# A change to a kernel

A Trainium2 kernel in raw Bass. Each change is traced through the code before it is run; then its result is given, and at the end why.

## The inputs

From the reference program:

~~~python
kernel_name = 'mk_adaln_d1_jaxref_r4_91c680'
~~~

The reference program's inputs, by name, type and shape:

~~~text
L0_attn_x: float32 [16, 512, 256]
L0_attn_Wq: float32 [512, 256]
L0_attn_Wkv_down: float32 [64, 256]
L0_attn_Wk_up: float32 [512, 64]
L0_attn_Wv_up: float32 [512, 64]
L0_attn_Wo: float32 [256, 512]
L0_ffn_Wr: float32 [256, 8]
L0_ffn_br: float32 [8]
L0_ffn_W1: float32 [8, 256, 1024]
L0_ffn_b1: float32 [8, 1024]
L0_ffn_W2: float32 [8, 1024, 256]
L0_ffn_b2: float32 [8, 256]
L0_ffn_gamma: float32 [256]
L0_ffn_beta: float32 [256]
L0_ffn_token_mask: int32 [4, 512]
L0_c: float32 [16, 256]
L0_wmod: float32 [256, 1536]
~~~

## The kernel

This version passes the check below. Parts that the changes do not touch are left out, as marked.

~~~python
from contextlib import ExitStack
import concourse.bass as bass
from concourse import mybir
F32, F32R = mybir.dt.float32, mybir.dt.float32r
U32, I32 = mybir.dt.uint32, mybir.dt.int32
ALU, ACT, AX = mybir.AluOpType, mybir.ActivationFunctionType, mybir.AxisListType
P = 128
NB, T, D = 16, 512, 256
H, R = 8, 64
KC = D // P
TC = T // P
NT = NB * T
# ... lines 13 to 17 left out
UNITS = H * TC
RSQRT_SEED, RSQRT_OPS = 0x5F3759DF, 13
class Stream:
    def __init__(self, sem, per, step, base):
        self.sem, self.per, self.step, self.base = sem, per, step, base
    def done(self, ins):
        ins.then_inc(self.sem, self.step)
    def wait(self, eng, b, k):
        value = b * (self.per * self.step) + (k + 1) * self.step + self.base
        if not isinstance(value, int) or value > self.base:
            eng.wait_ge(self.sem, value)
# ... lines 29 to 32 left out
def snap(eng, x):
    return x if isinstance(x, int) else eng.snap(x)
class PairStream:
    def __init__(self, sem, parity):
        self.sem, self.parity = sem, parity
    def done(self, ins):
        ins.then_inc(self.sem, 16)
    def wait(self, eng, b):
        eng.wait_ge(self.sem, b * 8 + (16 - 8 * self.parity))
class Chain:
    def __init__(self, eng, sem):
        self.eng, self.sem, self.n = eng, sem, 0
# ... lines 45 to 52 left out
def rsqrt_and_shift(dve, mv, v, y, t, nmr):
# ... lines 54 to 57 left out
    return [
        lambda: dve.tensor_scalar(v, mv[:, :, 1], EPS, None, ALU.add),
# ... lines 60 to 62 left out
        lambda: dve.scalar_tensor_tensor(out=nmr, in0=mv[:, :, 0], scalar=-1.0, in1=y, op0=ALU.mult, op1=ALU.mult)]
def build_program(nc, ap, out):
    top = ExitStack()
    with top:
        def sb(name, shape, dt=F32, ctx=top):
            return ctx.enter_context(nc.sbuf_tensor(name, shape, dt))
        def sem(name, ctx=top):
            return ctx.enter_context(nc.semaphore(name))
        PS = top.enter_context(nc.psum_tensor("PS", [P, 8, 512], F32))
        h2_dram = nc.dram_tensor("h2_rows", [NT + P, D], F32).ap()
        acc_dram = nc.dram_tensor("acc_rows", [NT + P, D], F32).ap()
        mod_dram = nc.dram_tensor("mod_rows", [NB, 5, D], F32).ap()
        ktab_dram = nc.dram_tensor("key_rows", [NT + P, E], F32).ap()
        m = dict(ktab_dram=ktab_dram, PS=PS, h2_dram=h2_dram, acc_dram=acc_dram, mod_dram=mod_dram)
        m["X1"] = sb("X1", [P, NCH, D])
        m["IDENT"] = sb("IDENT", [P, P])
        m["LOGITS"] = sb("LOGITS", [P, NCH, E])
        with ExitStack() as attn:
            def sba(name, shape, dt=F32):
                return sb(name, shape, dt, attn)
            for k, shape, dt in (
                    ("AH", [P, KC, H * R], F32R), ("AL", [P, KC, H * R], F32R),
# ... lines 85 to 92 stand in the diff
        m["INFO"] = sb("INFO", [1, 4 * E], I32)
        for phase in (route, experts):
            with ExitStack() as tiles:
                phase(nc, ap, m, sem, lambda name, shape, dt=F32: sb(name, shape, dt, tiles))
        with ExitStack() as tiles:
            last_norm(nc, out, m, sem, lambda name, shape, dt=F32: sb(name, shape, dt, tiles))
def setup(nc, ap, m, sem):
    PS, IDENT = m["PS"], m["IDENT"]
    with ExitStack() as ctx:
        def sb(name, shape, dt=F32):
            return ctx.enter_context(nc.sbuf_tensor(name, shape, dt))
        C = sb("C", [NB, D]); SG = sb("SG", [NB, D]); ST = sb("STc", [P, KC, NB])
        WM = sb("WM", [P, KC, 6 * D])
        WQ = sb("WQ", [R, H, D]); WK = sb("WK", [R, H, R]); WV = sb("WV", [R, H, R])
        WO = sb("WO", [P, KC, H * R]); WOT = sb("WOT", [R, H, D]); WD = sb("WD", [R, D])
# ... lines 108 to 114 stand in the diff
        silu_ps = PS[:, 0, 0:KC * NB].rearrange("p (k b) -> p k b", k=KC)
        modt_ps = PS[:, 1, 0:4 * NB].rearrange("p (j b) -> p j b", j=4)
        wdt_ps = PS[:, 2, 0:KC * R].rearrange("p (k r) -> p k r", k=KC)
        with nc.Block() as block:
# ... lines 119 to 124 stand in the diff
                sp.dma_start(WD[:, :], ap["L0_attn_Wkv_down"]).then_inc(s_w, 16)
                sp.dma_start(WQ[:, :, :], ap["L0_attn_Wq"].rearrange("(h d) n -> d h n", h=H)).then_inc(s_w, 16)
                sp.dma_start(WK[:, :, :], ap["L0_attn_Wk_up"].rearrange("(h d) n -> d h n", h=H)).then_inc(s_w, 16)
                sp.dma_start(WV[:, :, :], ap["L0_attn_Wv_up"].rearrange("(h d) n -> d h n", h=H)).then_inc(s_w, 16)
                sp.dma_start(WO[:, :, :], ap["L0_attn_Wo"].rearrange("(k p) n -> p k n", p=P)).then_inc(s_w, 16)
                sp.dma_start(m["WR"][:, :, :], ap["L0_ffn_Wr"].rearrange("(k p) n -> p k n", p=P)).then_inc(s_w, 16)
                sp.dma_start(m["BR"][:, :], ap["L0_ffn_br"].partition_broadcast(P)).then_inc(s_w, 16)
                sp.wait_ge(s_mr, 1)
                sp.dma_start(m["mod_dram"], MR[:, :, :]).then_inc(s_out, 16)
                sp.wait_ge(s_id, 3)
                sp.dma_start(m["h2_dram"][NT:NT + P, :], ZERO[:, :]).then_inc(s_out, 16)
                sp.dma_start(m["acc_dram"][NT:NT + P, :], ZERO[:, :]).then_inc(s_out, 16)
                sp.wait_ge(s_out, 48)
                sp.wait_ge(s_w, 16 * 7)
            @block.gpsimd
            def _(pool):
                pool.memset(IDENT[:, :], 0.0).then_inc(s_id, 1)
                pool.wait_ge(s_id, 1)
# ... lines 143 to 148 stand in the diff
                act.activation(SG[:, :], C[:, :], ACT.Silu).then_inc(s_act, 1)
                act.wait_ge(s_pe, PE_WDT)
                for j in range(2):
                    act.activation(m["DH"][:, :, j * R:(j + 1) * R], wdt_ps, ACT.Copy).then_inc(s_act, 1)
                act.wait_ge(s_pe, PE_A)
                for k in range(KC):
                    act.activation(m["AH"][:, k, :], PS[:, 3 + k, :], ACT.Copy, scale=float(R) ** -0.5).then_inc(s_act, 1)
                act.wait_ge(s_pe, PE_WOT)
# ... lines 157 to 168 stand in the diff
                pe.wait_ge(s_act, SILU)
                for k in range(KC):
                    last = pe.transpose(silu_ps[:, k, :], SG[:, k * P:(k + 1) * P], IDENT[0:NB, 0:NB])
                last.then_inc(s_pe, 1)
                pe.wait_ge(s_dve, 1)
                for j in range(3):
                    for k in range(KC):
                        last = pe.matmul(PS[0:NB, 5 + j, :], ST[:, k, :], WM[:, k, j * 512:(j + 1) * 512],
                                         start=(k == 0), stop=(k == KC - 1))
                last.then_inc(s_pe, 1)
# ... lines 179 to 182 left out
                last.then_inc(s_pe, 1)
                pe.wait_ge(s_w, 16 * 7)
                for k in range(KC):
                    last = pe.transpose(wdt_ps[:, k, :], WD[:, k * P:(k + 1) * P], IDENT[0:R, 0:R])
                last.then_inc(s_pe, 1)
                for k in range(KC):
                    for h in range(H):
                        last = pe.matmul(PS[:, 3 + k, h * R:(h + 1) * R], WQ[:, h, k * P:(k + 1) * P], WK[:, h, :],
                                         start=True, stop=True)
                last.then_inc(s_pe, 1)
                pe.wait_ge(s_dve, MODS_DONE)
                pe.wait_ge(s_act, AH_DONE)
                pe.wait_ge(s_dve, AL_DONE)
                for h in range(H):
                    for k in range(KC):
                        last = pe.transpose(PS[0:R, 4 + h // 2, (h % 2) * D + k * P:(h % 2) * D + (k + 1) * P],
                                            WO[:, k, h * R:(h + 1) * R], IDENT[:, :])
                last.then_inc(s_pe, 1)
                pe.wait_ge(s_act, WOT_DONE)
# ... lines 202 to 208 stand in the diff
                dve.wait_ge(s_pe, PE_SILU_T)
                chain(dve.tensor_copy(ST[:, :, :], silu_ps))
                dve.wait_ge(s_pe, PE_MODT)
                chain(dve.tensor_copy(m["SA"][:, :, :], modt_ps[:, 0:2, :]))
                chain(dve.tensor_scalar(m["CA1"][:, :, :], modt_ps[:, 2:4, :], 1.0, None, ALU.add))
                for j, src in enumerate((PS[0:NB, 6, 0:D], PS[0:NB, 7, D:2 * D])):
                    sign, g = MA[:, j, :], MR[:, 4 * j, :]
                    chain(dve.tensor_scalar(sign, src, 0.0, 2.0, ALU.is_ge, ALU.mult))
# ... lines 217 to 219 left out
                chain(dve.tensor_scalar(MR[:, 1, :], PS[0:NB, 7, 0:D], 1.0, None, ALU.add))
                chain(dve.tensor_copy(MR[:, 2, :], PS[0:NB, 6, D:2 * D]))
                dve.wait_ge(s_act, DH_DONE)
                for j in range(2):
                    chain(dve.tensor_tensor(m["DL"][:, :, j * R:(j + 1) * R], wdt_ps,
                                            m["DH"][:, :, j * R:(j + 1) * R].bitcast(F32), ALU.subtract))
                dve.wait_ge(s_act, AH_DONE)
                for k in range(KC):
                    chain(dve.scalar_tensor_tensor(out=m["AL"][:, k, :], in0=PS[:, 3 + k, :], scalar=float(R) ** -0.5,
                                                   in1=m["AH"][:, k, :].bitcast(F32), op0=ALU.mult,
# ... lines 230 to 237 stand in the diff
def attention(nc, ap, m, sem, sb):
    PS, IDENT, X1, LOGITS = m["PS"], m["IDENT"], m["X1"], m["LOGITS"]
    AH, AL, DH, DL, GH, GL, WR, BR = (m[k] for k in ("AH", "AL", "DH", "DL", "GH", "GL", "WR", "BR"))
# ... lines 241 to 249 stand in the diff
    XF = sb("XF", [P, 2, T])
    XH, XL = sb("XH", [P, H // 2, T], F32R), sb("XL", [P, H // 2, T], F32R)
    XN1, LTF, H2 = sb("XN1", [P, TC, D]), sb("LTF", [P, T]), sb("H2", [P, TC, D])
    TR = sb("TR", [P, KC * T])
    NF = TR[:, :].rearrange("p (k n) -> p k n", k=KC)
    H2T = TR[:, :].rearrange("p (c k n) -> p c k n", c=TC, k=KC)
    YT, GATE = sb("YT", [P, 2, D]), sb("GATE", [P, 16])
    norm = [dict(s6=sb(f"s6_{j}", [P, TC, 6]), mv=sb(f"mv_{j}", [P, TC, 2]), v=sb(f"v_{j}", [P, TC]),
                 y=sb(f"y_{j}", [P, TC]), t=sb(f"t_{j}", [P, TC]), nmr=sb(f"nmr_{j}", [P, TC])) for j in range(2)]
    streams = []
    def S(name, per, step=1, base=1):
        streams.append(Stream(sem(name), per, step, base))
        return streams[-1]
    s_st, s_mx, s_pv = S("st", UNITS), S("mx", UNITS), S("pv", UNITS)
    s_mt, s_q, s_proj, s_n1t, s_lat, s_vt, s_h2t, s_lg = (
        S("mt", H), S("q", 4), S("proj", TC), S("n1t", KC), S("lat", 1), S("vt", 1), S("h2t", TC), S("lg", 1))
    s_exp, s_qhi, s_latc, s_vhi, s_nf = S("exp", 2 * UNITS), S("qhi", 16), S("latc", 3), S("vhi", 1), S("nf", KC)
    s_xn1, s_xn2, s_h2c, s_xhi = S("xn1", TC), S("xn2", TC), S("h2c", TC), S("xhi", H // 2)
    s_mred, s_mrow, s_x, s_qlo, s_nhl, s_klo, s_vlo = (
        S("mred", UNITS), S("mrow", H), S("x", 4 * H), S("qlo", 8), S("nhl", 2 * KC), S("klo", 1), S("vlo", 1))
    s_y, s_x1, s_lgc, s_xlo = S("y", TC), S("x1", TC), S("lgc", 1), S("xlo", H // 2)
# ... lines 271 to 280 stand in the diff
        return PS[:, 2 + n % 2, :]
    def pv_bank(h):
        return PS[:, 4 + h % 2, :]
    AHEAD = 10
    JOBS = {3: [("mrow", 2, 0)], 5: [("n1t", 0, 1)], 6: [("proj", 0, -1)], 7: [("mrow", 3, 0)], 8: [("proj", 1, -1)],
            9: [("n1t", 1, 1)], 10: [("proj", 2, -1)], 11: [("mrow", 4, 0)], 12: [("proj", 3, -1)],
            13: [("lat", 0, 1)], 15: [("mrow", 5, 0)], 16: [("q", 0, 1)], 17: [("vt", 0, 1)], 19: [("mrow", 6, 0)],
            20: [("q", 1, 1)], 22: [("h2t", 0, -1)], 23: [("mrow", 7, 0), ("q", 2, 1)], 25: [("h2t", 1, -1)],
            26: [("h2t", 2, -1)], 27: [("mrow", 0, 1)], 28: [("h2t", 3, -1)], 29: [("lg", 0, -1)],
            31: [("mrow", 1, 1), ("q", 3, 1)]}
    ORDER = [j for n in range(UNITS) for j in JOBS.get(n, [])]
    LAG = {"mrow": 1, "proj": 1, "q": 2, "n1t": 1, "lat": 2, "vt": 1, "lg": 1, "h2t": 0}
# ... lines 293 to 297 left out
    FREED = {"mrow": (s_mrow, 1), "proj": (s_y, 1), "q": (s_qlo, 2), "n1t": (s_nf, 1), "lat": (s_klo, 1),
# ... lines 299 to 301 left out
    def exists(b):
        return not isinstance(b, int) or 0 <= b < NB
    def job_bank(job):
        return PS[:, 6 + banks[job], :]
    def wait_job_bank(eng, b, job):
        at = ORDER.index(job) - 1
        while True:
            kind, idx, off = ORDER[at % len(ORDER)]
            bb = b + at // len(ORDER) + off
            if isinstance(bb, int) and bb < 0 and at < -len(ORDER):
                return
            if banks[kind, idx, off] == banks[job] and exists(bb):
                stream, each = FREED[kind]
                stream.wait(eng, bb, idx * each + each - 1)
# ... lines 316 to 319 left out
    def batches(eng, body, looped=NB - 4):
# ... lines 321 to 324 left out
                body(i * 2 + (1 + j), (1 + j) % 2)
        for b in range(1 + looped, NB + 1):
            body(b, b % 2)
    with nc.Block() as block:
        @block.sync
        def _(sp):
            def load_x(b, par, row):
# ... lines 332 to 342 stand in the diff
                for n in range(UNITS):
                    if n % 4 == 3:
                        tb, h = unit(b, n + 5)
                        h = h // TC
                        if exists(tb):
                            s_mrow.wait(sp, tb, h)
                            s_mdma.done(sp.dma_start(Q2[R:R + 1, h, :].bitcast(F32), MROW[:, h % 2, :].bitcast(F32)))
                    if n == 31 and exists(b):
                        row = snap(sp, b + 0)
                        s_gbb.wait(sp, b - 1, TC - 1)
                        sp.dma_start(MODB[:, :, :], m["mod_dram"][bass.ds(row, 1), 0:4, :].rearrange("a j n -> (a j) n").partition_broadcast(P)
                                     ).then_inc(s_modin[par].sem, 16)
# ... lines 355 to 364 stand in the diff
                    tb, u = unit(b, n + 1)
                    if exists(tb):
                        s_exp.wait(pool, tb, 2 * u + 1)
                        s_pv.wait(pool, tb, u - 4)
                        s_plo.done(pool.tensor_tensor(PL[:, u % 4, :], PF[:, u % 2, :], PH[:, u % 4, :].bitcast(F32),
                                                      ALU.subtract))
                    pb, pp = b - 1, 1 - par
                    if exists(pb):
# ... lines 373 to 380 left out
                        if 26 <= n < 30:
                            c = n - 26
                            x = X1[:, bass.ds(pb * TC + c, 1), :].rearrange("p c n -> p (c n)")
# ... lines 384 to 386 left out
        def _(act):
            def body(b, par):
                for n in range(UNITS):
                    tb, u = unit(b, n + 1)
                    if exists(tb):
                        s_st.wait(act, tb, u)
                        s_pv.wait(act, tb, u - 4)
                        s_exp.done(act.activation(PH[:, u % 4, :], st_bank(u), ACT.Exp))
                        s_plo.wait(act, tb, u - 2)
                        s_exp.done(act.activation(PF[:, u % 2, :], st_bank(u), ACT.Exp))
                    for job in JOBS.get(n, []):
                        kind, idx, off = job
                        jb = b + off
                        if not exists(jb):
# ... lines 401 to 407 stand in the diff
                                for half in range(2):
                                    s_qhi.done(act.activation(Q1[half * R:(half + 1) * R, 2 * idx + odd, :],
                                                              bank[odd * R:(odd + 1) * R, :], ACT.Copy))
                        elif kind == "lat":
# ... lines 412 to 420 stand in the diff
                            s_vhi.done(act.activation(V1[:, jp, :, 0:R],
                                                      bank.rearrange("p (c r) -> p c r", c=TC)[:, :, 0:R], ACT.Copy))
                        elif kind == "n1t":
                            s_n1t.wait(act, jb, idx)
                            s_nhl.wait(act, jb - 1, 2 * idx + 1)
                            s_lg.wait(act, jb - 3, 0)
                            s_nf.done(act.activation(NF[:, idx, :], bank, ACT.Identity,
                                                     bias=m["SA"][:, idx, bass.ds(jb, 1)], scale=m["CA1"][:, idx, bass.ds(jb, 1)]))
                        elif kind == "h2t":
                            s_h2t.wait(act, jb, idx)
                            s_lg.wait(act, jb - 1, 0)
                            if exists(jb + 2):
                                s_nhl.wait(act, jb + 2, 2 * KC - 1)
                            s_h2c.done(act.activation(H2T[:, idx, :, :], bank[:, 0:D].rearrange("p (k n) -> p k n", k=KC),
                                                      ACT.Copy))
                    if n == 30 and exists(b - 1):
                        row = snap(act, (b - 1) * T)
                        s_hadd.wait(act, b - 1, TC - 1)
                        for dram in (m["h2_dram"], m["acc_dram"]):
                            rows = dram[bass.ds(row, T), :].rearrange("(c p) n -> p c n", p=P)
                            s_h2out.done(act.dma_start(rows, H2[:, :, :]))
                    if n < 4 and exists(b + 1):
# ... lines 443 to 445 left out
                        s_xn1.done(act.activation(XN1[:, c, :], X1[:, bass.ds((b + 1) * TC + c, 1), :].rearrange("p c n -> p (c n)"),
                                                  ACT.Identity, scale=norm[0]["y"][:, c:c + 1], bias=norm[0]["nmr"][:, c:c + 1]))
                    if n in (17, 18) and exists(b - 1):
                        for c in (2 * n - 34, 2 * n - 33):
# ... lines 450 to 452 left out
                            s_xn2.done(act.activation(H2[:, c, :], X1[:, bass.ds((b - 1) * TC + c, 1), :].rearrange("p c n -> p (c n)"),
                                                      ACT.Identity, scale=norm[1]["y"][:, c:c + 1], bias=norm[1]["nmr"][:, c:c + 1]))
                    if n % 8 == 4:
                        xb, p = (b, n // 8 - 1) if n > 4 else (b - 1, 3)
                        if exists(xb):
                            s_x.wait(act, xb, 4 * (2 * p + 1) + 3)
                            s_proj.wait(act, xb - 1, TC - 1)
                            s_xhi.done(act.activation(XH[:, p, :], XF[:, p % 2, :], ACT.Copy))
            batches(act, body)
            s_h2out.wait(act, NB - 1, 1)
        @block.vector
# ... lines 464 to 480 stand in the diff
                    pending.pop(0)()
            def norm_scale(which, nb):
                w, st = norm[which], s_norm[which]
                def queue(k, issue):
                    def go():
                        if k == 2 * TC:
                            (s_xn1, s_xn2)[which].wait(dve, nb - 1, TC - 1)
                        st.wait(dve, nb, k - 1)
                        st.done(issue())
                    pending.append(go)
                for k, issue in enumerate(rsqrt_and_shift(dve, w["mv"][:, :, :], *(w[x][:, :] for x in ("v", "y", "t", "nmr")))):
                    queue(2 * TC + k, issue)
            def normalise(b, n, place):
                xb, h = (b, (n - 5) // 4) if n >= 5 else (b - 1, H - 1)
                part = (n - 1) % 4
                if n == 0 or not exists(xb):
                    return
                bank, p, odd = pv_bank(h), h // 2, h % 2
                if (part, place) == (0, 1):
                    s_pv.wait(dve, xb, TC * h + TC - 1)
                    s_x.wait(dve, xb, 4 * h - 1)
                    s_x.done(dve.transpose(RECT[:, :], bank[R:P, :]))
                elif (part, place) == (1, 0):
                    s_x.wait(dve, xb, 4 * h)
                    s_x.done(dve.reciprocal(RDEN[:, :], RECT[:, :].rearrange("p (g j) -> p g j", j=32)[:, :, 0]))
                elif (part, place) == (1, 1):
                    s_x.wait(dve, xb, 4 * h + 1)
                    s_x.done(dve.transpose(RECT[:, :], RDEN[:, :].unsqueeze(2).broadcast_to([R, T // 32, 32])))
                elif (part, place) == (2, 0):
# ... lines 510 to 513 left out
                    s_x.done(dve.tensor_tensor(XF[odd * R:(odd + 1) * R, p % 2, :], bank[0:R, :], RECT[:, :], ALU.mult))
            def body(b, par):
                pb, pp, nb = b - 1, 1 - par, b + 2
                for n in range(UNITS):
                    normalise(b, n, 0)
                    step()
                    for job in [x for x in ORDER if (at_slot(x) + LAG[x[0]]) % UNITS == n]:
                        kind, idx, off = job
                        jb = b + off - (at_slot(job) + LAG[kind]) // UNITS
                        if not exists(jb):
# ... lines 524 to 534 stand in the diff
                                s_qlo.done(dve.tensor_tensor(Q2[0:R, h, :], bank[odd * R:(odd + 1) * R, :],
                                                             Q1[odd * R:(odd + 1) * R, h, :].bitcast(F32), ALU.subtract))
                        elif kind == "proj":
                            s_modin[pp].wait(dve, jb)
                            s_proj.wait(dve, jb, idx)
                            s_x1.wait(dve, jb, idx - 1)
                            s_y.done(dve.tensor_tensor(YT[:, idx % 2, :], bank[:, 0:D], MODB[:, 0, :], ALU.mult))
                            s_y.wait(dve, jb, idx)
# ... lines 543 to 549 stand in the diff
                            s_nhl.done(dve.tensor_copy(NHI[:, idx, :], NF[:, idx, :]))
                            s_nhl.wait(dve, jb, 2 * idx)
# ... lines 552 to 558 stand in the diff
                            s_vlo.done(dve.tensor_tensor(V2[:, jp, :, 0:R], bank.rearrange("p (c r) -> p c r", c=TC)[:, :, 0:R],
                                                         V1[:, jp, :, 0:R].bitcast(F32), ALU.subtract))
                        elif kind == "lg":
                            s_lg.wait(dve, jb, idx)
                            s_lgc.done(dve.tensor_tensor(
                                LOGITS[:, bass.ds(jb * TC, TC), :], bank[:, 0:TC * E].rearrange("p (c e) -> p c e", c=TC),
                                BR[:, :].unsqueeze(1).broadcast_to([P, TC, E]), ALU.add))
                    step()
                    tb, u = unit(b, n + AHEAD)
                    if exists(tb):
                        h, c = u // TC, u % TC
                        s_mx.wait(dve, tb, u)
                        if c == 0:
                            s_mt.wait(dve, tb, h - 2)
                        s_mred.done(dve.tensor_reduce(NMAX[:, h % 2, c:c + 1], mx_bank(u), AX.X, ALU.max, negate=True))
                    if n % 8 == 5:
                        xb, p = (b, n // 8 - 1) if n > 5 else (b - 1, 3)
                        if exists(xb):
                            s_xhi.wait(dve, xb, p)
                            s_xlo.done(dve.tensor_tensor(XL[:, p, :], XF[:, p % 2, :], XH[:, p, :].bitcast(F32), ALU.subtract))
                    normalise(b, n, 1)
                    step()
# ... lines 581 to 587 stand in the diff
                        norm_scale(1, pb)
                    step()
# ... lines 590 to 596 stand in the diff
                    if exists(tb):
                        h, c, kp = u // TC, u % TC, (par + (n + 1) // UNITS) % 2
                        s_exp.wait(pe, tb, 2 * (u - 2) + 1)
                        if c == 0:
                            s_mdma.wait(pe, tb, h)
                            s_qlo.wait(pe, tb, h)
                        keys = slice(c * P, (c + 1) * P)
                        pe.matmul(st_bank(u), K1[:, kp, keys], Q1[:, h, :], start=True, stop=False)
                        s_st.done(pe.matmul(st_bank(u), K2[:, kp, keys], Q2[:, h, :], start=False, stop=True))
                    tb, u = unit(b, n + AHEAD)
                    if exists(tb):
# ... lines 608 to 612 left out
                        s_mx.done(pe.matmul(mx_bank(u), Q1[:, h, c * P:(c + 1) * P], K1[:, kp, :], start=True, stop=True))
                    for job in JOBS.get(n, []):
                        kind, idx, off = job
                        jb = b + off
                        if not exists(jb):
                            continue
                        wait_job_bank(pe, b, job)
                        bank = job_bank(job)
                        jp = (par + off) % 2
                        if kind == "mrow":
                            s_mred.wait(pe, jb, TC * idx + TC - 1)
                            s_mt.done(pe.transpose(bank[0:TC, 0:P], NMAX[:, idx % 2, :], IDENT[:, :]))
                        elif kind == "q":
                            s_nhl.wait(pe, jb, 3)
                            cols = slice(2 * idx * R, 2 * (idx + 1) * R)
                            for k in range(KC):
                                last = hi_lo_matmul(pe, bank, (AH[:, k, cols], AL[:, k, cols]),
                                                    (NHI[:, k, :], NLO[:, k, :]), k == 0, k == KC - 1)
                            s_q.done(last)
                        elif kind == "lat":
                            s_nhl.wait(pe, jb, 3)
                            for k in range(KC):
                                last = hi_lo_matmul(pe, bank, (DH[:, k, :], DL[:, k, :]),
                                                    (NHI[:, k, :], NLO[:, k, :]), k == 0, k == KC - 1)
                            s_lat.done(last)
                        elif kind == "vt":
                            s_latc.wait(pe, jb, 2)
                            for c in range(TC):
                                last = pe.transpose(bank[:, c * P:(c + 1) * P], LTF[:, c * P:(c + 1) * P], IDENT[:, :])
                            s_vt.done(last)
                        elif kind == "n1t":
                            s_xn1.wait(pe, jb, TC - 1)
                            for c in range(TC):
                                last = pe.transpose(bank[:, c * P:(c + 1) * P], XN1[:, c, idx * P:(idx + 1) * P], IDENT[:, :])
                            s_n1t.done(last)
                        elif kind == "proj":
                            s_xhi.wait(pe, jb, 3)
                            s_xlo.wait(pe, jb, 3)
                            rows = slice(idx * P, (idx + 1) * P)
                            for p in range(H // 2):
                                last = hi_lo_matmul(pe, bank[:, 0:D], (XH[:, p, rows], XL[:, p, rows]),
                                                    (GH[:, p, :], GL[:, p, :]), p == 0, p == H // 2 - 1)
                            s_proj.done(last)
                        elif kind == "h2t":
                            s_hadd.wait(pe, jb, idx)
                            for k in range(KC):
                                last = pe.transpose(bank[:, k * P:(k + 1) * P], H2[:, idx, k * P:(k + 1) * P], IDENT[:, :])
                            s_h2t.done(last)
                        elif kind == "lg":
                            s_h2c.wait(pe, jb, TC - 1)
                            for c in range(TC):
                                for k in range(KC):
                                    last = pe.matmul(bank[:, c * E:(c + 1) * E], H2T[:, c, k, :], WR[:, k, :],
# ... lines 666 to 668 left out
                    if exists(tb):
# ... lines 670 to 674 left out
                        bank = pv_bank(h)
                        pe.matmul(bank, V1[:, vp, c, :], PH[:, u % 4, :], start=(c == 0), stop=False)
                        pe.matmul(bank, V2[:, vp, c, :], PH[:, u % 4, :], start=False, stop=False)
                        s_plo.wait(pe, tb, u)
                        s_pv.done(pe.matmul(bank, V1[:, vp, c, :], PL[:, u % 4, :], start=False, stop=(c == TC - 1)))
            batches(pe, body)
def route(nc, ap, m, sem, sb):
    PS, IDENT, LOGITS = m["PS"], m["IDENT"], m["LOGITS"]
# ... lines 683 to 691 left out
    KT, JUNK, GT, EQT, SEL, SCAN, DST, ZT = (sb(x, [P, T]) for x in ("KT", "JUNK", "GT", "EQT", "SEL", "SCAN", "DST", "ZT"))
# ... lines 693 to 705 left out
    NBR, NBD = sb("NBR", [1, 6, E]), sb("NBD", [P, E])
# ... lines 707 to 720 left out
    with nc.Block() as block:
        @block.gpsimd
        def _(pool):
# ... lines 724 to 744 left out
            with pool.Fori(0, STEPS // 2) as i:
                for par in range(2):
                    j = i * 2 + par
                    pool.wait_ge(s_oe, j + 1)
                    pool.tensor_tensor(OA[:, par, :, :], OE[:, par, :, :],
                                       tok[:, bass.ds(j * RING, RING)].unsqueeze(2).broadcast_to([P, RING, SLOTC]),
                                       ALU.mult).then_inc(s_oa, 1)
        @block.scalar
        def _(act):
# ... lines 754 to 756 left out
            act.activation(KT[:, :], kt_ps, ACT.Copy).then_inc(s_exp, 1)
# ... lines 758 to 799 left out
        def _(dve):
# ... lines 801 to 839 left out
            with dve.Fori(0, NBITS // STEP) as i:
                for r in range(STEP):
# ... lines 842 to 846 left out
                    dve.tensor_scalar(OFF[:, :], cnt_ps, float(CAP), BITF[:, bass.ds(bit, 1)], ALU.is_lt, ALU.mult).then_inc(s_ab, 1)
                    dve.wait_ge(s_ab, bit + 1)
                    dve.scalar_tensor_tensor(out=CAND[:, :], in0=CAND[:, :], scalar=OFF[:, :], in1=BITU[:, bass.ds(bit + 1, 1)],
# ... lines 850 to 878 left out
            nb, act_, cum, cua, z = (NBR[:, j, :] for j in range(5))
            link(dve.tensor_copy(nb, nb_ps[0:1, :]))
            link(dve.tensor_scalar(act_, nb, 0.0, None, ALU.is_gt))
            link(dve.memset(z, 0.0))
            link(dve.tensor_tensor_scan(cum, nb, z, 0.0, ALU.add, ALU.add))
            link(dve.tensor_tensor_scan(cua, act_, z, 0.0, ALU.add, ALU.add))
            link(dve.tensor_tensor(cum, cum, nb, ALU.subtract))
            link(dve.tensor_tensor(cua, cua, act_, ALU.subtract))
            for j, row in enumerate((nb, cum, cua)):
# ... lines 888 to 901 left out
            with dve.Fori(0, STEPS // 2) as i:
                for par in range(2):
                    j = i * 2 + par
                    dve.wait_ge(s_mm, j + 1)
                    dve.tensor_tensor(OE[:, par, :, :], IOT[:, 0:SLOTC].unsqueeze(1).broadcast_to([P, RING, SLOTC]),
                                      AF[:, bass.ds(j * RING, RING)].unsqueeze(2).broadcast_to([P, RING, SLOTC]),
                                      ALU.is_equal).then_inc(s_oe, 1)
                    dve.tensor_tensor(OB[:, par, :, :], IOT[:, :].unsqueeze(1).broadcast_to([P, RING, P]),
                                      BF[:, bass.ds(j * RING, RING)].unsqueeze(2).broadcast_to([P, RING, P]),
# ... lines 911 to 914 left out
def experts(nc, ap, m, sem, sb):
    PS, IDENT, IDX, INFO = m["PS"], m["IDENT"], m["IDX"], m["INFO"]
    FC, BT = F // P, BLK // P
    MAXB = CAP // BLK
# ... lines 919 to 929 left out
    def S(name, per, step=1, base=1):
# ... lines 931 to 945 left out
    def each(eng, expert, block):
        with eng.Fori(0, E) as e:
            nb = eng.value_load(INFO[0:1, bass.ds(e, 1)], min_val=0, max_val=MAXB)
            g0 = eng.value_load(INFO[0:1, bass.ds(e + E, 1)], min_val=0, max_val=E * MAXB)
            a = eng.value_load(INFO[0:1, bass.ds(e + 2 * E, 1)], min_val=0, max_val=E)
            with eng.If(nb > 0):
                if expert is not None:
                    expert(e, a, g0)
                if block is not None:
                    with eng.Fori(0, nb) as k:
                        block(e, a, g0 + k, k)
    with nc.Block() as blk:
        @blk.sync
        def _(sp):
# ... lines 960 to 963 left out
            def expert(e, a, g):
                k_row, f_row = sp.snap(e * KC), sp.snap(e * FC)
                s_w1l.wait(sp, a, -1)
                s_w1.done(sp.dma_start(W1F[:, :, :], w1[:, bass.ds(k_row, KC), :]))
                s_w2l.wait(sp, a, -1)
                s_w2.done(sp.dma_start(W2F[:, :, :], w2[:, bass.ds(f_row, FC), :]))
            each(sp, expert, None)
        @blk.gpsimd
        def _(pool):
# ... lines 973 to 977 left out
            def gate(j):
                pool.tensor_tensor(GATE[:, j:j + 1], GATE[:, GATES_USED:], GATE[:, GATES_USED:], ALU.add)
            def scatter(g):
                s_y.wait(pool, g, -1)
                for t in range(BT):
                    if t:
                        s_sc.wait(pool, g, t - 1)
                    gate(4 + t)
                    off = bass.IndirectOffsetOnAxis(ap=TOKS[:, t:t + 1], axis=0)
                    s_sc.done(pool.indirect_dma_start(out=m["acc_dram"], out_offset=off, in_=YS[:, t, :], in_offset=None,
                                                      compute_op=ALU.add))
            def block(e, a, g, k):
                s_toks.wait(pool, g, -1)
                gate(0)
                for t in range(BT):
                    s_tokg.done(pool.tensor_copy(TOKG[:, t:t + 1], IDX[:, bass.ds(e * (CAP // P) + k * BT + t, 1)]))
                s_tokg.wait(pool, g, BT - 1)
                s_t.wait(pool, g, -1)
                gate(1)
                for t in range(BT):
                    off = bass.IndirectOffsetOnAxis(ap=TOKG[:, t:t + 1], axis=0)
                    pool.indirect_dma_start(out=XG[:, t, :], out_offset=None, in_=m["h2_dram"], in_offset=off).then_inc(s_gx.sem, 16)
                s_gate.wait(pool, g, -1)
                gate(2)
                for t in range(BT):
                    off = bass.IndirectOffsetOnAxis(ap=TOKG[:, t:t + 1], axis=0)
# ... lines 1004 to 1006 left out
                gate(3)
# ... lines 1008 to 1015 left out
        def _(act):
            def expert(e, a, g):
                s_w1.wait(act, a, 0)
                s_m2.wait(act, g, -1)
                s_w1h.done(act.activation(W1H[:, :, :], W1F[:, :, :], ACT.Copy))
                s_w2.wait(act, a, 0)
                s_w2h.done(act.activation(W2H[:, :, :], W2F[:, :, :], ACT.Copy))
            def block(e, a, g, k):
                for f in range(FC):
                    s_m1.wait(act, g, f)
                    s_hl.wait(act, g, max(f - 4, -1))
                    s_gelu.done(act.activation(HF[:, f % 4, :], h_bank(f), ACT.Gelu, bias=B1[:, bass.ds(e * FC + f, 1)]))
            act.wait_ge(s_b1t, 1)
            act.activation(B1[:, :], xt_bank[:, 0:E * FC], ACT.Copy).then_inc(s_b1, 1)
# ... lines 1030 to 1032 left out
        def _(dve):
# ... lines 1034 to 1038 left out
            def block(e, a, g, k):
# ... lines 1040 to 1048 left out
                for t in range(BT):
                    s_gate.done(dve.tensor_copy(GATES[:, t:t + 1], GK[:, t, bass.ds(e, 1)]))
# ... lines 1051 to 1058 left out
                for t in range(BT):
                    s_y.done(dve.tensor_tensor(YS[:, t, :], y_bank(t), B2[:, bass.ds(e, 1), :].rearrange("p a n -> p (a n)"), ALU.add))
# ... lines 1061 to 1104 left out
def last_norm(nc, out, m, sem, sb):
    X1 = m["X1"]
    GB = 4
    GC, GROUPS = GB * TC, NB // GB
    A, GBG = sb("A", [P, NCH, D]), sb("GBG", [P, NB, D])
# ... lines 1110 to 1113 left out
    def S(name, per, step=1, base=1):
        return Stream(sem(name), per, step, base)
    s_in = [[S(f"tin{par}{q}", 1, 16) for q in range(GB)] for par in range(2)]
    s_n, s_xn, s_mul, s_add = ([S(f"{x}{par}", per) for par in range(2)] for x, per in (
        ("tn", OPS), ("txn", GC), ("tmul", GB), ("tadd", GB)))
    s_gbg, s_out = sem("tgbg"), sem("tout")
    acc_rows = m["acc_dram"][0:NT, :].rearrange("(c p) n -> p c n", p=P)
    out_rows = out.rearrange("b (c p) n -> p (b c) n", p=P)
    def chunk(i, par, c):
        return A[:, bass.ds((i * 2 + par) * GC + c, 1), :].rearrange("p c n -> p (c n)")
    with nc.Block() as block:
        @block.sync
        def _(sp):
            start(sp, s_in[0] + s_in[1])
            with sp.Fori(0, GROUPS // 2) as i:
                for par in range(2):
                    for q in range(GB):
                        row = sp.snap((i * 2 + par) * GC + q * TC)
                        s_n[par].wait(sp, i, -1)
                        s_in[par][q].done(sp.dma_start(A[:, bass.ds(row, TC), :], acc_rows[:, bass.ds(row, TC), :]))
        @block.vector
        def _(dve):
            def stats(i, par):
                st, k = s_n[par], 0
                s_xn[par].wait(dve, i, -1)
                for q in range(GB):
                    s_in[par][q].wait(dve, i, 0)
                    st.done(dve.memset(GATE[:, par * GB + q:par * GB + q + 1], 0.0))
                    for c in range(q * TC, (q + 1) * TC):
                        st.done(dve.bn_stats(S6[:, par, c, :], chunk(i, par, c)))
                    k += TC + 1
                st.wait(dve, i, k - 1)
                st.done(dve.memset(GATE[:, 2 * GB + par:2 * GB + par + 1], 0.0))
                for c in range(GC):
                    st.done(dve.bn_aggr(MV[:, par, c, :], S6[:, par, c, :]))
                k += GC + 1
                for issue in rsqrt_and_shift(dve, MV[:, par, :, :], VAR[:, par, :], Y[:, par, :], TMP[:, par, :], NMR[:, par, :]):
                    st.wait(dve, i, k - 1)
                    st.done(issue())
                    k += 1
                assert k == OPS
            def scale(i, par):
                for q in range(GB):
                    s_xn[par].wait(dve, i, (q + 1) * TC - 1)
                    a = A[:, bass.ds((i * 2 + par) * GC + q * TC, TC), :]
                    g = GBG[:, bass.ds((i * 2 + par) * GB + q, 1), :].broadcast_to([P, TC, D])
# ... lines 1160 to 1172 left out
        def _(act):
            start(act, s_xn)
            s_in[0][GB - 1].wait(act, 0, 0)
# ... lines 1176 to 1183 left out
        def _(pool):
            start(pool, s_add)
            with pool.Fori(0, GROUPS // 2) as i:
                for par in range(2):
                    for q in range(GB):
                        row = pool.snap((i * 2 + par) * GC + q * TC)
                        s_mul[par].wait(pool, i, q)
                        x = X1[:, bass.ds(row, TC), :]
                        s_add[par].done(pool.tensor_tensor(x, x, A[:, bass.ds(row, TC), :], ALU.add))
                        s_add[par].wait(pool, i, q)
                        pool.dma_start(out_rows[:, bass.ds(row, TC), :], x).then_inc(s_out, 16)
            pool.wait_ge(s_out, 16 * NB)
def kernel(**inputs):
# ... lines 1197 to 1201 left out
    for name, value in inputs.items():
        arrays[f"in_{name}"] = np.ascontiguousarray(value)
        aps[name] = nc.dram_tensor(f"in_{name}", arrays[f"in_{name}"].shape, mybir.dt.from_np(arrays[f"in_{name}"].dtype),
                                   kind="ExternalInput").ap()
    out = nc.dram_tensor("out_x", (NB, T, D), F32, kind="ExternalOutput").ap()
    build_program(nc, aps, out)
    return run(nc, [arrays], core_ids=[0]).results[0]["out_x"]
~~~

## The check

Each version is built for the chip and then run in the instruction-level simulator with its race detector on. The run must end, and the outputs must be finite and agree with the reference within bounds. A version can fail by a data race, a semaphore race, a deadlock, NaN or inf, wrong values, a read of memory that it has not written, or a refusal by the build. The simulator fills memory that was never written with NaN and refuses most reads of bytes that still belong to an earlier tile.

## Change 1, to the kernel above

~~~diff
--- before.py
+++ after.py
@@ -85,8 +85,11 @@
                     ("DH", [P, KC, 2 * R], F32R), ("DL", [P, KC, 2 * R], F32R),
                     ("GH", [P, H // 2, D], F32R), ("GL", [P, H // 2, D], F32R),
                     ("WR", [P, KC, E], F32), ("BR", [P, E], F32),
-                    ("SA", [P, KC, NB], F32), ("CA1", [P, KC, NB], F32)):
+                    ("SA", [P, KC, NB], F32), ("CA1", [P, KC, NB], F32),
+                    ("K2", [P, 2, T], F32R), ("Q2", [P, H, T], F32R),
+                    ("V1", [P, 2, TC, 2 * R], F32R), ("V2", [P, 2, TC, 2 * R], F32R)):
                 m[k] = sba(k, shape, dt)
+            m["s_xin"] = [PairStream(sem(f"xin{j}"), j) for j in range(2)]
             setup(nc, ap, m, sem)
             attention(nc, ap, m, sem, sba)
         m["IDX"] = sb("IDX", [P, E * CAP // P], U32)
@@ -108,7 +111,7 @@
         GB = sb("GBs", [NB, 2, D])
         MR = sb("MR", [NB, 5, D])
         MA = sb("MA", [NB, 2, D]); ZERO = sb("ZERO", [P, D])
-        s_in, s_w, s_id, s_out = (sem(x) for x in ("s_in", "s_w", "s_id", "s_setout"))
+        s_in, s_w, s_id, s_const, s_out = (sem(x) for x in ("s_in", "s_w", "s_id", "s_const", "s_setout"))
         s_pe, s_act, s_dve, s_mr = (sem(x) for x in ("s_setpe", "s_setact", "s_setdve", "s_mr"))
         MODS_DONE, AL_DONE = 13, 17
         PE_SILU_T, PE_MODT, PE_WDT, PE_A, PE_WOT, PE_G = 1, 3, 4, 5, 6, 7
@@ -119,6 +122,9 @@
             @block.sync
             def _(sp):
                 sp.dma_start(C[:, :], ap["L0_c"]).then_inc(s_in, 16)
+                for b in range(2):
+                    m["s_xin"][b].done(sp.dma_start(m["X1"][:, b * TC:(b + 1) * TC, :],
+                                                    ap["L0_attn_x"][b].rearrange("(c p) n -> p c n", p=P)))
                 sp.dma_start(WM[:, :, :], ap["L0_wmod"].rearrange("(k p) n -> p k n", p=P)).then_inc(s_in, 16)
                 for j, name in enumerate(("L0_ffn_gamma", "L0_ffn_beta")):
                     sp.dma_start(GB[:, j, :], ap[name].partition_broadcast(NB)).then_inc(s_in, 16)
@@ -143,6 +149,12 @@
                 pool.affine_select(out=IDENT[:, :], in_=IDENT[:, :], compare_op=ALU.not_equal, fill=1.0, base=0,
                                    pattern=[[-1, P]], channel_multiplier=1).then_inc(s_id, 1)
                 pool.memset(ZERO[:, :], 0.0).then_inc(s_id, 1)
+                pool.wait_ge(s_id, 3)
+                K2, Q2, V1, V2 = (m[x] for x in ("K2", "Q2", "V1", "V2"))
+                for i, (part, value) in enumerate(((K2[R:P, :, :], 0.0), (K2[R:R + 1, :, :], 1.0), (Q2[R:P, :, :], 0.0),
+                                                   (V1[:, :, :, R:2 * R], 1.0), (V2[:, :, :, R:2 * R], 0.0))):
+                    pool.memset(part.bitcast(F32), value).then_inc(s_const, 1)
+                    pool.wait_ge(s_const, i + 1)
             @block.scalar
             def _(act):
                 act.wait_ge(s_in, 64)
@@ -157,12 +169,12 @@
                 for j in range(4):
                     act.activation(WOT[:, 2 * j:2 * j + 2, :], PS[0:R, 4 + j, :].rearrange("p (h n) -> p h n", h=2),
                                    ACT.Copy).then_inc(s_act, 1)
-                act.wait_ge(s_pe, PE_G)
                 for j in range(4):
+                    act.wait_ge(s_pe, PE_G + j)
                     for odd in range(2):
                         act.activation(m["GH"][odd * R:(odd + 1) * R, j, :], PS[0:R, j, odd * D:(odd + 1) * D],
                                        ACT.Copy).then_inc(s_act, 1)
-            SILU, DH_DONE, AH_DONE, WOT_DONE, GH_DONE = 1, 3, 5, 9, 17
+            SILU, DH_DONE, AH_DONE, WOT_DONE = 1, 3, 5, 9
             @block.tensor
             def _(pe):
                 pe.wait_ge(s_id, 2)
@@ -202,7 +214,8 @@
                 for h in range(H):
                     last = pe.matmul(PS[0:R, h // 2, (h % 2) * D:(h % 2 + 1) * D], WV[:, h, :], WOT[:, h, :],
                                      start=True, stop=True)
-                last.then_inc(s_pe, 1)
+                    if h % 2:
+                        last.then_inc(s_pe, 1)
             @block.vector
             def _(dve):
                 chain = Chain(dve, s_dve)
@@ -230,8 +243,8 @@
                                                    op1=ALU.subtract))
                 chain(dve.tensor_tensor(MR[:, 3, :], MR[:, 4, :], GB[:, 1, :], ALU.mult))
                 dve.tensor_tensor(MR[:, 4, :], MR[:, 4, :], GB[:, 0, :], ALU.mult).then_inc(s_mr, 1)
-                dve.wait_ge(s_act, GH_DONE)
                 for j in range(4):
+                    dve.wait_ge(s_act, WOT_DONE + 2 * j + 2)
                     for odd in range(2):
                         chain(dve.tensor_tensor(m["GL"][odd * R:(odd + 1) * R, j, :], PS[0:R, j, odd * D:(odd + 1) * D],
                                                 m["GH"][odd * R:(odd + 1) * R, j, :].bitcast(F32), ALU.subtract))
@@ -241,9 +254,9 @@
     x_rows = ap["L0_attn_x"].rearrange("b (c p) n -> p (b c) n", p=P)
     NHI, NLO = sb("NHI", [P, KC, T], F32R), sb("NLO", [P, KC, T], F32R)
     MODB = sb("MODB", [P, 4, D])
-    K1, K2 = sb("K1", [P, 2, T], F32R), sb("K2", [P, 2, T], F32R)
-    V1, V2 = sb("V1", [P, 2, TC, 2 * R], F32R), sb("V2", [P, 2, TC, 2 * R], F32R)
-    Q1, Q2 = sb("Q1", [P, H, T], F32R), sb("Q2", [P, H, T], F32R)
+    K1, K2 = sb("K1", [P, 2, T], F32R), m["K2"]
+    V1, V2 = m["V1"], m["V2"]
+    Q1, Q2 = sb("Q1", [P, H, T], F32R), m["Q2"]
     NMAX, MROW = sb("NMAX", [P, 2, TC]), sb("MROW", [TC, 2, P], F32R)
     PF, PH, PL = sb("PF", [P, 2, T]), sb("PH", [P, 4, T], F32R), sb("PL", [P, 4, T], F32R)
     RECT, RDEN = sb("RECT", [R, T]), sb("RDEN", [R, T // 32])
@@ -271,10 +284,9 @@
     NORM_OPS = 2 * TC + RSQRT_OPS
     s_norm = [S("norm1", NORM_OPS), S("norm2", NORM_OPS)]
     s_plo, s_hmul, s_hadd, s_gbb = S("plo", UNITS), S("hmul", TC), S("hadd", TC), S("gbb", TC)
-    s_xin = [PairStream(sem(f"xin{j}"), j) for j in range(2)]
+    s_xin = m["s_xin"]
     s_modin = [PairStream(sem(f"modin{j}"), j) for j in range(2)]
     s_mdma, s_h2out = S("mdma", H, 16), S("h2out", 2, 16)
-    s_const = sem("s_attn_const")
     def st_bank(n):
         return PS[:, n % 2, :]
     def mx_bank(n):
@@ -332,11 +344,7 @@
                 sp.dma_start(X1[:, bass.ds(row, TC), :], x_rows[:, bass.ds(row, TC), :]
                              ).then_inc(s_xin[par].sem, 16)
             def body(b, par):
-                if isinstance(b, int) and b == -2:
-                    sp.wait_ge(s_const, 5)
-                    load_x(0, 0, 0)
-                    load_x(1, 1, TC)
-                elif exists(b + 3):
+                if not (isinstance(b, int) and b == -2) and exists(b + 3):
                     row = snap(sp, (b + 3) * TC)
                     s_norm[0].wait(sp, b + 1, 2 * TC - 1)
                     load_x(b + 3, 1 - par, row)
@@ -355,10 +363,6 @@
             batches(sp, body)
         @block.gpsimd
         def _(pool):
-            for i, (part, value) in enumerate(((K2[R:P, :, :], 0.0), (K2[R:R + 1, :, :], 1.0), (Q2[R:P, :, :], 0.0),
-                                               (V1[:, :, :, R:2 * R], 1.0), (V2[:, :, :, R:2 * R], 0.0))):
-                pool.memset(part.bitcast(F32), value).then_inc(s_const, 1)
-                pool.wait_ge(s_const, i + 1)
             start(pool, streams)
             def body(b, par):
                 for n in range(UNITS):
@@ -401,7 +405,11 @@
                             continue
                         bank = job_bank(job)
                         jp = (par + off) % 2
-                        if kind == "q":
+                        if kind == "mrow":
+                            s_mt.wait(act, jb, idx)
+                            s_mdma.wait(act, jb, idx - 2)
+                            s_mrow.done(act.activation(MROW[:, idx % 2, :], bank[0:TC, 0:P], ACT.Copy))
+                        elif kind == "q":
                             s_q.wait(act, jb, idx)
                             s_st.wait(act, jb - 1, 8 * idx + 7)
                             for odd in range(2):
@@ -412,9 +420,10 @@
                             s_lat.wait(act, jb, 0)
                             s_st.wait(act, jb - 2, UNITS - 1)
                             s_latc.done(act.activation(K1[0:R, jp, :], bank[0:R, :], ACT.Copy))
-                            s_latc.done(act.activation(K2[0:R, jp, :], bank[0:R, :], ACT.Copy))
                             s_vt.wait(act, jb - 1, 0)
                             s_latc.done(act.activation(LTF[:, :], bank, ACT.Copy))
+                            s_latc.wait(act, jb, 0)
+                            s_latc.done(act.activation(K2[0:R, jp, :], K1[0:R, jp, :].bitcast(F32), ACT.Copy))
                         elif kind == "vt":
                             s_vt.wait(act, jb, 0)
                             s_pv.wait(act, jb - 2, UNITS - 1)
@@ -464,17 +473,17 @@
         def _(dve):
             def gate(which, c):
                 dve.memset(GATE[:, which * 8 + c:which * 8 + c + 1], 0.0)
-            def norm_stats(which, nb, chunks):
+            def norm_stats(which, nb, c):
                 w, st = norm[which], s_norm[which]
-                if chunks[0] == 0:
+                if c == 0:
                     st.wait(dve, nb, -1)
-                gate(which, chunks[0])
-                for c in chunks:
-                    st.done(dve.bn_stats(w["s6"][:, c, :], X1[:, bass.ds(nb * TC + c, 1), :].rearrange("p c n -> p (c n)")))
-                st.wait(dve, nb, 2 * chunks[0] + len(chunks) - 1)
-                gate(which, 4 + chunks[0])
-                for c in chunks:
-                    st.done(dve.bn_aggr(w["mv"][:, c, :], w["s6"][:, c, :]))
+                gate(which, c)
+                st.done(dve.bn_stats(w["s6"][:, c, :], X1[:, bass.ds(nb * TC + c, 1), :].rearrange("p c n -> p (c n)")))
+                if c == TC - 1:
+                    st.wait(dve, nb, c)
+                    gate(which, TC)
+                    for k in range(TC):
+                        st.done(dve.bn_aggr(w["mv"][:, k, :], w["s6"][:, k, :]))
             pending = []
             def step():
                 if pending:
@@ -524,11 +533,7 @@
                             continue
                         bank = job_bank(job)
                         jp = (par + off + (at_slot(job) + LAG[kind]) // UNITS) % 2
-                        if kind == "mrow":
-                            s_mt.wait(dve, jb, idx)
-                            s_mdma.wait(dve, jb, idx - 2)
-                            s_mrow.done(dve.tensor_copy(MROW[:, idx % 2, :], bank[0:TC, 0:P]))
-                        elif kind == "q":
+                        if kind == "q":
                             for odd in range(2):
                                 s_qhi.wait(dve, jb, 4 * idx + 2 * odd + 1)
                                 h = 2 * idx + odd
@@ -543,7 +548,7 @@
                             x = X1[:, bass.ds(jb * TC + idx, 1), :].rearrange("p c n -> p (c n)")
                             s_x1.done(dve.tensor_tensor(x, YT[:, idx % 2, :], x, ALU.add))
                             s_x1.wait(dve, jb, idx)
-                            norm_stats(1, jb, [idx])
+                            norm_stats(1, jb, idx)
                         elif kind == "n1t":
                             s_nf.wait(dve, jb, idx)
                             s_q.wait(dve, jb - 1, 3)
@@ -552,7 +557,7 @@
                             s_nhl.done(dve.tensor_tensor(NLO[:, idx, :], NF[:, idx, :], NHI[:, idx, :].bitcast(F32),
                                                          ALU.subtract))
                         elif kind == "lat":
-                            s_latc.wait(dve, jb, 2)
+                            s_latc.wait(dve, jb, 1)
                             s_klo.done(dve.tensor_tensor(K1[R:P, jp, :], bank[R:P, :], K1[0:R, jp, :].bitcast(F32), ALU.subtract))
                         elif kind == "vt":
                             s_vhi.wait(dve, jb, 0)
@@ -581,7 +586,7 @@
                     if n in (18, 20, 22, 24) and exists(nb):
                         if n == 18:
                             s_xin[par].wait(dve, nb)
-                        norm_stats(0, nb, [(n - 18) // 2])
+                        norm_stats(0, nb, (n - 18) // 2)
                     if n == 26 and exists(nb):
                         norm_scale(0, nb)
                     if n == 13 and exists(pb):
@@ -590,7 +595,6 @@
             batches(dve, body)
         @block.tensor
         def _(pe):
-            pe.wait_ge(s_const, 5)
             def body(b, par):
                 for n in range(UNITS):
                     tb, u = unit(b, n + 1)
~~~

### Trace

1. The hunks in order.
- `build_program`: K2, Q2, V1, V2 and the `s_xin` semaphores are allocated before `setup`.
- `setup`: new semaphore `s_const`.
- Sync queue: two loads of X1 on `s_xin[0]`, `s_xin[1]`, placed after the load of C.
- Pool: five constant memsets of K2, Q2, V1, V2 move here, after `pool.wait_ge(s_id, 3)`.
- Scalar: the wait `PE_G` becomes `PE_G + j`; banks 0 to 3, GH.
- Tensor: `s_pe` is incremented at every odd h of the G matmuls.
- Vector: the wait `GH_DONE` becomes `WOT_DONE + 2 * j + 2`; GL.
- `attention`: names taken from `m`; `s_attn_const`, its memsets and two waits are removed; the first two `load_x` calls are removed.
- Scalar "mrow": the MROW copy moves from DVE to ACT.
- Scalar "lat": the order becomes K1, LTF, K2, and K2 is copied from K1.
- Vector: `norm_stats` is regrouped; the "lat" wait goes from index 2 to 1.

2. G matmuls. Before them `s_pe` stands at PE_WOT = 6. Head h writes bank h // 2: h = 0,1 bank 0, up to h = 6,7 bank 3. Increments at h = 1, 3, 5, 7 give 7, 8, 9, 10, and ACT waits `PE_G + j` = 7..10 before reading bank j. Does one increment on h = 1 cover h = 0? The Trainium skill, "TensorE: Matmul & The Clock Gate", states that matmuls start and end in program order. While ACT reads bank 0, PE writes banks 1 to 3, which are other banks.

3. GL on DVE. `s_act` is 9 after the WOT copies; the GH copies give 10, 11 for j = 0 and 16, 17 for j = 3. DVE waits 11, 13, 15, 17, so both ACT reads of bank j have finished before DVE reads it, and ACT is then on bank j+1. For j = 3 the value equals the old GH_DONE = 17. The PE write of bank j precedes through ACT's wait.

4. X1 loads in setup. `PairStream.wait` asks `b * 8 + (16 - 8 * parity)`: batch 0 needs 16, batch 1 needs 8 + 8 = 16, batch 2 needs 32, batch 3 needs 32. Each setup load gives 16 to its own semaphore. The reader waits `s_xin[par].wait(dve, nb)` at n = 18 with nb = b + 2 = 0 and 1. Can the next load on `s_xin[1]` (batch 3, issued in body 0) mix with the first? It stands behind `s_norm[0].wait(sp, b + 1, 2 * TC - 1)`, which follows DVE's wait for batch 1. `s_in` still counts C, WM and two GB loads, 64. No line in setup reads X1, and the loads stay unwaited until attention, where the semaphore still exists.

5. Constant memsets. Each is followed by `pool.wait_ge(s_const, i + 1)`, so K2[R:P] = 0 precedes K2[R:R+1] = 1. The removed waits were `sp.wait_ge(s_const, 5)` and `pe.wait_ge(s_const, 5)`. The pool now reaches 5 inside setup's block. What orders that before PE's first read of K2[:, kp, keys]? The pool runs `start(pool, streams)` afterwards, and streams have base 1, so a wait such as `s_mdma.wait(pe, tb, h)` asks, for batch 0, (h+1)·16 + 1, a value that includes the base. The body of `start` is left out. The DMA into Q2[R:R+1] waits `s_mrow`, also with base 1. DH and AH, written in setup, cross the same block boundary.

6. Space. K2 4 KiB, Q2 16 KiB, V1 and V2 4 KiB each, 28 KiB, are now live during setup. Setup's own tiles: WM 12 KiB, WQ and WOT 8 KiB each, the rest about 20 KiB. X1 takes 64 KiB at 64 chunks, the weight tiles about 18 KiB. The setup total is near 160 KiB, and the attention peak is unchanged.

7. MROW on ACT. The waits `s_mt.wait(act, jb, idx)` and `s_mdma.wait(act, jb, idx - 2)` are the ones DVE had, and `FREED["mrow"]` still names `s_mrow`, 8 per batch. The output [TC, P] float32r from PSUM partitions 0..3 is the same form as ACT's copies into K1. Deadlock? At n = 3 ACT waits for PE's transpose at slot 3, which needs `s_mred` up to unit 11, done by DVE at n = 1. The `s_mdma` wait for head 0 needs the sync DMA of n = 31 in the previous body, which needs mrow 0 from slot 27 of that body. PE at slot 3 waits `s_exp` for unit 2, issued by ACT at n = 1. Every dependency lies earlier.

8. "lat" on ACT. New indices: 0 = K1[0:R], 1 = LTF, 2 = K2[0:R]. DVE's `s_latc.wait(dve, jb, 1)` covers both ACT reads of the bank and the K1[0:R] it subtracts; the third copy reads SBUF only, and DVE writes K1[R:P], other partitions. `s_latc.wait(act, jb, 0)` closes the same-engine read of K1. The bank is freed by `s_klo`, after index 1. PE's `s_latc.wait(pe, jb, 2)` before "vt" covers LTF and K2, and `s_st.wait(act, jb - 2, UNITS - 1)` still guards the overwrite of K2[:, jp]. K2 receives K1's already rounded value, the same number. PE's waits in lines 608 to 612 are left out; those matmuls read K1 only.

9. `norm_stats` counts. Old order: stats, aggr per chunk, indices 0..7. New: stats 0..3, then aggr 4..7, still 2·TC. `st.wait(dve, nb, c)` at c = 3 asks index 3, all four stats. `norm_scale` waits k - 1 = 7 first. The sync wait on index 7 is still the last aggr. `gate(which, TC)` writes column which·8 + 4, distinct from columns 0..3.

10. Does the order of calls hold? For which = 1 the proj jobs run on DVE at n = 7, 9, 11, 13; at n = 13 the job loop precedes `norm_scale(1, pb)`. For which = 0, c = 3 falls at n = 24, before n = 26. Overwrites of s6 and mv for the next batch stand behind `st.wait(dve, nb, -1)`, the last rsqrt operation of the batch before. ACT's waits before XN1 and XN2 are left out; they read y and nmr, whose indices are unchanged.

11. No printed line yields a fault. The riskiest new access is DVE's read of the "lat" bank with the shortened wait, closed by `s_latc.wait(dve, jb, 1)` now following ACT's last bank read. Next are PE's reads of the constants, resting on the pool's in-block waits and the stream bases. The version is expected to pass, with a data race the remaining risk.

Verdict before the run: it passes the check (chance of passing: 80 in 100).

### Result

The version passed the check.

## Why change 1 passed

A near version failed with a data race:

~~~text
RaceCondition: Serialization hazard (Pool instruction with Q7 core 4 writing SBUF partitions 64-79 then Pool instruction with Q7 core 0 writing SBUF partitions 64-79): the earlier instruction is Pool instruction #8 and engine Pool is only synchronized with Pool instructions through #5 when the current instruction issues; two Q7 cores both reading, or both writing, the same 16 SBUF partitions at the same time can corrupt data and hang the Pool engine (seen on trn2 hardware). Make the Pool engine wait for the earlier instruction's completion before it issues the current one.
Earlier instruction:
[cut]
~~~

From that version to this one:

~~~diff
--- before.py
+++ after.py
@@ -150,4 +150,5 @@
                                    pattern=[[-1, P]], channel_multiplier=1).then_inc(s_id, 1)
                 pool.memset(ZERO[:, :], 0.0).then_inc(s_id, 1)
+                pool.wait_ge(s_id, 3)
                 K2, Q2, V1, V2 = (m[x] for x in ("K2", "Q2", "V1", "V2"))
                 for i, (part, value) in enumerate(((K2[R:P, :, :], 0.0), (K2[R:R + 1, :, :], 1.0), (Q2[R:P, :, :], 0.0),
~~~

The place that could most easily have broken is the Pool stream in `setup`, where the five constant memsets now follow `pool.memset(ZERO[:, :], 0.0).then_inc(s_id, 1)`.

The rule comes from the message: two Q7 cores writing the same 16 SBUF partitions need a completion wait between the instructions. The Trainium skill, "GPSIMD Engine Reference", likewise states that consecutive Pool instructions are no barrier between cores.

Cores are counted from the operand's start partition. `ZERO[:, :]` starts at 0, so core 4 writes partitions 64-79. `K2[R:P, :, :]` starts at R = 64, so core 0 writes those partitions. This matches the near version's message, "Q7 core 4 writing SBUF partitions 64-79 then ... Q7 core 0". The printed message names no tensors. The K2 memset is the first Pool write that starts at partition 64, and the earlier instruction is the ZERO memset or the `affine_select` on `IDENT[:, :]`: both start at partition 0, and without the added line the Pool has waited for neither. Different tiles do not help, since the hazard goes by partition.

`pool.wait_ge(s_id, 3)` closes it: `s_id` reaches 3 only after the IDENT memset, the `affine_select` and the ZERO memset complete. The near version lacks exactly that line. Inside the loop, `pool.wait_ge(s_const, i + 1)` separates each memset from the next. In the old place they stood first in the Pool stream of a new block. The pass is a simulator result; a chip was not run.

The trace in hindsight. Step 7 holds one false number: the sync DMA of head 0 is issued at n = 27 of the previous body (n + 5 = 32, unit 0 of the next batch), while n = 31 sends head 1. That dependency still lies earlier, so the step's conclusion stands. Step 1 listed `pool.wait_ge(s_id, 3)`, but no step tested what it guards. Of the order among Pool instructions, step 5 checked only the waits inside the memset loop, and step 11 ranked the "lat" wait as riskiest, so the ZERO and K2 core overlap was missed. Steps 2, 3, 8 and 9 carried the forecast, and their counts hold. Step 5 rested on the left-out `start`, step 8 on left-out PE waits and step 10 on left-out ACT waits; step 6 took 64 chunks for an unprinted NCH. The pass settles these doubts for the simulator only.

To carry over. When Pool instructions are moved next to others on the Pool queue, compare start partitions. Where different Q7 cores write the same 16 partitions, even in different tiles, look for a wait on the earlier instruction's completion.
